# Merging of the in-block attention levels into `blocks`: per-level predicated copies and the level-to-PSUM-bank assignment

A Trainium2 kernel in raw Bass, reviewed for correctness before it was run.

## The reference

~~~python
import numpy as np
import jax
import jax.numpy as jnp
def _softmax(x, axis=-1):
    return jax.nn.softmax(x, axis=axis)
def _gelu(x):
    return jax.nn.gelu(x, approximate=True)
def _silu(x):
    return jax.nn.silu(x)
def _sigmoid(x):
    return jax.nn.sigmoid(x)
def _layernorm(x, axis=-1, eps=1e-05):
    m = jnp.mean(x, axis=axis, keepdims=True)
    v = jnp.var(x, axis=axis, keepdims=True)
    return (x - m) / jnp.sqrt(v + eps)
def _scatter_add(tgt, idx, src, axis=0):
    return tgt.at[idx].add(src)
def _segment_sum(src, seg, n):
    return jax.ops.segment_sum(src, seg, n)
kernel_name = 'mk_decoder_preln_d1_seqx_r4_79855b'
def setup_inputs(seed: int=0):
    np.random.seed(seed)
    _w = jnp.asarray
    def _rec_inputs():
        import jax
        import jax.numpy as jnp
        _rk = jax.random.key(seed)
        x = -0.0003929 + 0.9999 * jax.random.normal(jax.random.fold_in(_rk, 1), (16, 128, 256), jnp.float32)
        _lenS = 128 - jax.random.randint(jax.random.fold_in(_rk, 7), (16,), 0, max(1, 128 // 4) + 1, jnp.int32)
        _lenS2 = 128 - jax.random.randint(jax.random.fold_in(_rk, 8), (16,), 0, max(1, 128 // 4) + 1, jnp.int32)
        _ctx_1024P = jax.random.normal(jax.random.fold_in(_rk, 11), (16, 16, 256), jnp.float32)
        _ctx_1024c = jax.random.dirichlet(jax.random.fold_in(_rk, 511), 0.3 * jnp.ones((16,), jnp.float32), (16, 128))
        _ctx_1024t = jnp.einsum('bsk,bkd->bsd', _ctx_1024c, _ctx_1024P)
        _ctx_1024t = _ctx_1024t * jax.lax.rsqrt(jnp.mean(jnp.square(_ctx_1024t)) + 1e-12) * 0.953939
        ctx_1024 = 2.81802e-05 + 1.00001 * (_ctx_1024t + 0.3 * jax.random.normal(jax.random.fold_in(_rk, 611), (16, 128, 256), jnp.float32))
        return (x, ctx_1024)
    x, ctx_1024 = _rec_inputs()
    def _L0_attn_setup():
        import jax, jax.numpy as jnp
        import numpy as np
        B, T, D = (4, 512, 256)
        H, DK, DV = (8, 128, 128)
        def _l2norm(u, eps=1e-12):
            n = jnp.sqrt(jnp.sum(u * u, axis=-1, keepdims=True))
            return u / jnp.maximum(n, eps)
        key = jax.random.key(seed)
        ks = jax.random.split(key, 6)
        s = 0.02
        x = jax.random.normal(ks[0], (B, T, D), dtype=jnp.float32)
        Wq = jax.random.normal(ks[1], (D, H * DK), dtype=jnp.float32) * s
        Wk = jax.random.normal(ks[2], (D, H * DK), dtype=jnp.float32) * s
        Wv = jax.random.normal(ks[3], (D, H * DV), dtype=jnp.float32) * s
        Wg = jax.random.normal(ks[4], (D, H * DK), dtype=jnp.float32) * s
        Wo = jax.random.normal(ks[5], (H * DV, D), dtype=jnp.float32) * s
        return {'x': x, 'Wq': Wq, 'Wk': Wk, 'Wv': Wv, 'Wg': Wg, 'Wo': Wo}
    _L0_attn_all = _L0_attn_setup()
    _L0_attn_in = {k: v for k, v in _L0_attn_all.items() if k in ('Wq', 'Wk', 'Wv', 'Wg', 'Wo')}
    del _L0_attn_all
    def _L0_xattn_setup():
        import jax, jax.numpy as jnp
        import numpy as np
        B, S, T = (8, 512, 512)
        D_SRC, D_TGT = (256, 256)
        key = jax.random.key(seed)
        k1, k2, k3 = jax.random.split(key, 3)
        X_src = jax.random.normal(k1, (B, S, D_SRC), dtype=jnp.float32)
        X_tgt = jax.random.normal(k2, (B, T, D_TGT), dtype=jnp.float32)
        W = jax.random.normal(k3, (D_SRC, D_TGT), dtype=jnp.float32) * (1.0 / np.sqrt(D_TGT))
        return {'X_src': X_src, 'X_tgt': X_tgt, 'W': W}
    _L0_xattn_all = _L0_xattn_setup()
    _L0_xattn_in = {k: v for k, v in _L0_xattn_all.items() if k in ('W',)}
    del _L0_xattn_all
    def _L0_ffn_setup():
        import jax, jax.numpy as jnp
        import numpy as np
        TOP_K = 2
        key = jax.random.key(seed)
        ks = jax.random.split(key, 6)
        B, S, D, BN, E = (32, 512, 256, 64, 8)
        return {'x': jax.random.normal(ks[0], (B, S, D), dtype=jnp.float32), 'gate_w': jax.random.normal(ks[1], (E, D), dtype=jnp.float32) * 0.02, 'down_w': jax.random.normal(ks[2], (E, BN, D), dtype=jnp.float32) * 0.02, 'down_b': jax.random.normal(ks[3], (E, BN), dtype=jnp.float32) * 0.02, 'up_w': jax.random.normal(ks[4], (E, D, BN), dtype=jnp.float32) * 0.02, 'up_b': jax.random.normal(ks[5], (E, D), dtype=jnp.float32) * 0.02}
    _L0_ffn_all = _L0_ffn_setup()
    _L0_ffn_in = {k: v for k, v in _L0_ffn_all.items() if k in ('gate_w', 'down_w', 'down_b', 'up_w', 'up_b')}
    del _L0_ffn_all
    return {'x': x, 'ctx_1024': ctx_1024, 'L0_attn_Wq': _L0_attn_in['Wq'], 'L0_attn_Wk': _L0_attn_in['Wk'], 'L0_attn_Wv': _L0_attn_in['Wv'], 'L0_attn_Wg': _L0_attn_in['Wg'], 'L0_attn_Wo': _L0_attn_in['Wo'], 'L0_xattn_W': _L0_xattn_in['W'], 'L0_ffn_gate_w': _L0_ffn_in['gate_w'], 'L0_ffn_down_w': _L0_ffn_in['down_w'], 'L0_ffn_down_b': _L0_ffn_in['down_b'], 'L0_ffn_up_w': _L0_ffn_in['up_w'], 'L0_ffn_up_b': _L0_ffn_in['up_b']}
def reference(x, ctx_1024, L0_attn_Wq, L0_attn_Wk, L0_attn_Wv, L0_attn_Wg, L0_attn_Wo, L0_xattn_W, L0_ffn_gate_w, L0_ffn_down_w, L0_ffn_down_b, L0_ffn_up_w, L0_ffn_up_b):
    import jax
    import jax.numpy as jnp
    def _L0_attn_ref(x, Wq, Wk, Wv, Wg, Wo):
        import jax, jax.numpy as jnp
        import numpy as np
        B, T, D = (4, 512, 256)
        H, DK, DV = (8, 128, 128)
        def _l2norm(u, eps=1e-12):
            n = jnp.sqrt(jnp.sum(u * u, axis=-1, keepdims=True))
            return u / jnp.maximum(n, eps)
        Bb, Tt, _ = x.shape
        q = _l2norm((x @ Wq).reshape(Bb, Tt, H, DK))
        k = _l2norm((x @ Wk).reshape(Bb, Tt, H, DK))
        v = (x @ Wv).reshape(Bb, Tt, H, DV)
        alpha = jax.nn.sigmoid(x @ Wg).reshape(Bb, Tt, H, DK)
        def step(S, qkva):
            q_t, k_t, v_t, a_t = qkva
            S = a_t[..., None] * S + k_t[..., None] * v_t[:, :, None, :]
            o_t = jnp.einsum('bhkv,bhk->bhv', S, q_t)
            return (S, o_t)
        S0 = jnp.zeros((Bb, H, DK, DV), dtype=x.dtype)
        xs = (q.swapaxes(0, 1), k.swapaxes(0, 1), v.swapaxes(0, 1), alpha.swapaxes(0, 1))
        _, o = jax.lax.scan(step, S0, xs)
        o = o.swapaxes(0, 1).reshape(Bb, Tt, H * DV)
        return o @ Wo
    def _L0_xattn_ref(X_src, X_tgt, W):
        import jax, jax.numpy as jnp
        import numpy as np
        B, S, T = (8, 512, 512)
        D_SRC, D_TGT = (256, 256)
        X_tgt_proj = jnp.einsum('btd,sd->bts', X_tgt, W)
        scores = jnp.einsum('bsd,btd->bst', X_src, X_tgt_proj)
        alpha = jax.nn.softmax(scores, axis=-1)
        return jnp.einsum('bst,btd->bsd', alpha, X_tgt)
    def _L0_ffn_ref(x, gate_w, down_w, down_b, up_w, up_b):
        import jax, jax.numpy as jnp
        import numpy as np
        TOP_K = 2
        pooled = x.mean(axis=1)
        gate = jax.nn.softmax(pooled @ gate_w.T, axis=-1)
        top_w, top_i = jax.lax.top_k(gate, TOP_K)
        top_w = top_w / (top_w.sum(axis=-1, keepdims=True) + 1e-08)
        Wd = down_w[top_i]
        bd = down_b[top_i]
        Wu = up_w[top_i]
        bu = up_b[top_i]
        h = jax.nn.gelu(jnp.einsum('bsd,bkcd->bksc', x, Wd) + bd[:, :, None, :], approximate=False)
        h = h * top_w[:, :, None, None]
        out = jnp.einsum('bksc,bkdc->bsd', h, Wu)
        out = out + (top_w[:, :, None] * bu).sum(axis=1)[:, None, :]
        return out
    x = x + _L0_attn_ref(_layernorm(x, axis=-1), L0_attn_Wq, L0_attn_Wk, L0_attn_Wv, L0_attn_Wg, L0_attn_Wo)
    x = x + _L0_xattn_ref(_layernorm(x, axis=-1), ctx_1024, L0_xattn_W)
    x = x + _L0_ffn_ref(_layernorm(x, axis=-1), L0_ffn_gate_w, L0_ffn_down_w, L0_ffn_down_b, L0_ffn_up_w, L0_ffn_up_b)
    return x
_drawn_inputs = setup_inputs
def setup_inputs(seed=0):
    import zlib
    import numpy as np
    out = dict(_drawn_inputs(seed))
    spreads = {}
    factors = {'L0_attn_Wg': 22.992,
     'L0_ffn_gate_w': 4.259,
     'L0_ffn_down_w': 4.481,
     'L0_ffn_down_b': 8.0,
     'L0_ffn_up_w': 4.363,
     'L0_ffn_up_b': 5.885}
    for name, (base, spread) in spreads.items():
        noise = np.random.default_rng([zlib.crc32(name.encode()), seed]).standard_normal(out[name].shape)
        drawn = base * np.exp(spread * noise) if base else spread * noise
        out[name] = jnp.asarray(drawn.astype(out[name].dtype))
    for name, factor in factors.items():
        out[name] = (out[name] * factor).astype(out[name].dtype)
    return out
~~~

## The kernel before

This version failed with a data race:

~~~text
RaceCondition: Single-core race (core 0)
WRITE(blocks) without proper synchronization with prior op WRITE(blocks) which is DVE instruction #31, but this WRITE is only synchronized with DVE instructions through #27.
Prior Instruction I-1335 : DVE CopyPredicated out=[dt.float32@blocks_set:[[256, 128], [1, 128]]] in=[dt.uint32@owned_set:[[768, 128], [1, 128]], dt.float32@bank_lo_set:[[512, 128], [1, 128]]] 
Current Instruction I-1336 : DVE CopyPredicated out=[dt.float32@blocks_set:[[256, 128], [1, 128]]] in=[dt.uint32@owned_set+128:[[768, 128], [1, 128]], dt.float32@bank_lo_set+128:[[512, 128], [1, 128]]] 
~~~

Parts that the change does not touch are left out, as marked.

~~~python
from contextlib import ExitStack
import numpy as np
import concourse.bass as bass
from concourse import mybir
P = 128
F32 = mybir.dt.float32
F32R = mybir.dt.float32r
U32 = mybir.dt.uint32
ALU = mybir.AluOpType
ACT = mybir.ActivationFunctionType
AX = mybir.AxisListType.X
LN_EPS = 1e-5
NORM_EPS = 1e-12
TOPW_EPS = 1e-8
LEVELS = 7
BLOCK = 32
OUTER = LEVELS - 1
INNER = 5
def shape_constants(sequences):
    ident = np.eye(P, dtype=np.float32)
    s = np.arange(P)[:, None] % BLOCK
    t = np.arange(BLOCK)[None, :]
    owned = [s == t] + [((s >> (l + 1)) == (t >> (l + 1))) & ((s >> l) % 2 == 0) & ((t >> l) % 2 == 1)
                        for l in range(INNER)]
    owned = np.stack([np.tile(m, (1, sequences)) for m in owned], axis=1).astype(np.float32)
    experts = np.broadcast_to(np.arange(8, dtype=np.float32), (P, 8)).copy()
    return ident, owned, experts
def decoder_kernel(nc, x, ctx, ctxT, wq, wk, wv, wg, wo, xwT, gateT, downT, down_b, up, up_b,
                   ident_c, owned_c, experts_c, out):
    B, T, D = x.shape
    H = wq.shape[1] // P
    KC = D // P
    GB = 4
    NG = B // GB
    N = GB * T
    E = gateT.shape[1]
    EJ = downT.shape[1] // P
    assert T == P and D == 256 and N == 512 and E == 8
    with ExitStack() as stack:
        def sb(name, shape, dt=F32):
            return stack.enter_context(nc.sbuf_tensor(name, shape, dt))
        def bank(name):
            return stack.enter_context(nc.psum_tensor(name, [P, 512], F32))
        def sem(name):
            return stack.enter_context(nc.semaphore(name))
        HI, LO = 0, 1
# ... lines 47 to 56 left out
        N_IN = GB * BLOCK
        owned = sb("owned", [P, 1 + INNER, N_IN])
        experts = sb("experts", [P, E])
        ones = sb("ones", [P, 1])
# ... lines 61 to 82 left out
        v_sb = sb("v_sb", [P, 2, GB, P])
        blocks = sb("blocks", [P, 2, GB, BLOCK])
        attnT = sb("attnT", [P, GB, T])
        o_sb = sb("o_sb", [P, GB, P])
# ... lines 87 to 99 left out
        top_val = sb("top_val", [P, GB, 8])
        top_idx = sb("top_idx", [P, GB, 8], U32)
        top_num = sb("top_num", [P, GB, 8])
        is_first = sb("is_first", [P, GB, E])
# ... lines 104 to 119 left out
        DOWN = 4
        bank_q, bank_k, bank_gv, bank_lo, bank_hi, bank_o, tail0, tail1 = (
            bank(n) for n in ("bank_q", "bank_k", "bank_gv", "bank_lo", "bank_hi", "bank_o", "tail0", "tail1"))
        tails = (tail0, tail1)
        w_hi, w_split, xT_hi = sem("w_hi"), sem("w_split"), sem("xT_hi")
# ... lines 125 to 128 left out
        ident_in, consts_set = sem("ident_in"), sem("consts_set")
        g_mm, q_mm, k_mm, v_mm, norm_mm, level_mm, o_mm, oT_mm = (
            sem(n) for n in ("g_mm", "q_mm", "k_mm", "v_mm", "norm_mm", "level_mm", "o_mm", "oT_mm"))
        tail_mm = (sem("tail_mm0"), sem("tail_mm1"))
        tail_free = (sem("tail_free0"), sem("tail_free1"))
        alpha_set, q_set, k_set, oT_set, attnT_set = (
            sem(n) for n in ("alpha_set", "q_set", "k_set", "oT_set", "attnT_set"))
        gate_exp_set = sem("gate_exp_set")
        self_set, v_raw_set = sem("self_set"), sem("v_raw_set")
        level0_set, decayed, span_set, masked, blocks_set, norm_sq_set, v_set, o_set = (
            sem(n) for n in ("level0_set", "decayed", "span_set", "masked", "blocks_set", "norm_sq_set",
                             "v_set", "o_set"))
        ln_stat, ln_var, ln_out = sem("ln_stat"), sem("ln_var"), sem("ln_out")
        ln_rstd, rnorm_set, x_res_set = sem("ln_rstd"), sem("rnorm_set"), sem("x_res_set")
        half_mm, half_out, half_row, half_rstd = (
            (sem(n + "0"), sem(n + "1")) for n in ("half_mm", "half_out", "half_row", "half_rstd"))
        row_stat, max_set, pooled_set, gated_set, gate_max_set, logits_set, small, weighted = (
            sem(n) for n in ("row_stat", "max_set", "pooled_set", "gated_set", "gate_max_set", "logits_set",
                             "small", "weighted"))
        (XT0, XT1, WO0, WO1, X2T0, X2T1, SCORES, PT, AV0, AV1, X3T0, X3T1,
         GATE, H0, H1, H2, H3, WT, KEY0, UPA, UPB, KEY1) = range(22)
        def fills(i, f):
            if isinstance(i, int) and i == 0:
                return 0 if f <= XT1 else 1
            left_out = 0
            if isinstance(i, int) and i == NG:
                left_out = 7 if f == UPB else 6
            return 11 * i - 9 + f // 2 - left_out
        def norms_done(i, k):
            if isinstance(i, int) and i == 0:
                return 0
            return 3 * i - 2 + k
        (MM_WO, MM_X2T, MM_SCORES, MM_PT, MM_AV, MM_X3T) = range(1, 7)
        (TO_X2T, TO_PROBS, TO_PT, TO_X3T) = range(1, 5)
        (AT_MID, AT_STATS, AT_MEAN, AT_VAR, AT_XN, AT_MAX, AT_NEG_MAX, AT_RSUM,
         AT_MID2, AT_STATS2, AT_MEAN2, AT_VAR2, AT_XN2, AT_POOLED, AT_X3T) = range(1, 16)
        half_bank = ((bank_k, bank_q), (bank_lo, bank_hi))
        def positive(engine, s, value):
            if not isinstance(value, int) or value > 0:
                engine.wait_ge(s, value)
        def view(tensor, start, dims):
            whole = tensor[:]
            return bass.AP(whole.tensor, whole.offset + start, [list(whole.ap[0])] + dims)
        SMALL = 11
        N_W, N_C = 16 * 6, 16 * 2
        block = stack.enter_context(nc.Block())
        @block.sync
        def _(sp):
            def load_x(i):
                sp.dma_start(x_next[:], x[bass.ts(i, GB)].rearrange("b t d -> t b d")).then_inc(x_in, 16)
            def load_ctxT(i):
                for c in range(KC):
                    sp.dma_start(ctxT_sb[:, c], ctxT[bass.ts(i, GB), P * c:P * c + P].rearrange("b p t -> p b t")
                                 ).then_inc(ctxT_in, 16)
            def load_ctx(i):
                sp.dma_start(ctx_sb[:], ctx[bass.ts(i, GB)].rearrange("b t d -> t b d")).then_inc(ctx_in, 16)
            load_x(0)
            sp.dma_start(ident[:], ident_c).then_inc(ident_in, 16)
            for dst, src, s in ((stage_g, wg, wg_in), (stage_q, wq, wq_in), (stage_k, wk, wk_in),
                                (stage_v, wv, wv_in)):
                sp.dma_start(dst.rearrange("p (c n) -> p c n", c=KC),
                             src.rearrange("(c p) n -> p c n", p=P)).then_inc(s, 16)
            for dst, src in ((owned, owned_c), (experts, experts_c)):
                sp.dma_start(dst[:], src).then_inc(c_in, 16)
            load_ctxT(0)
            load_ctx(0)
            sp.dma_start(wo_sb[:], wo.rearrange("(h p) n -> p h n", p=P)).then_inc(w_in, 16)
            for dst, src in ((xw_sb, xwT), (gate_sb, gateT)):
# ... lines 197 to 205 left out
            def store(i):
                ended = isinstance(i, int) and i == NG
                for f in (UPB, UPA if ended else KEY1):
                    sp.wait_ge(tail_free[f % 2], fills(i, f) + 1)
                sp.dma_start(out[bass.ts(i - 1, GB)].rearrange("b t d -> t b d"), out_sb[:]).then_inc(out_free, 16)
            def body(i, last):
                sp.wait_ge(tail_mm[1], fills(i, XT1))
                load_ctxT(i)
                if not last:
                    sp.wait_ge(x_res_set, i + 1)
                    sp.wait_ge(ln_out, norms_done(i, 0) + 1)
# ... lines 217 to 226 left out
        def _(pool):
            nc.gpsimd.memset(neg_half[:], -0.5)
            nc.gpsimd.memset(ones[:], 1.0)
            nc.gpsimd.memset(out_sb[:], 0.0).then_inc(out_free, 16)
            nc.gpsimd.memset(blocks[:], 0.0)
            nc.gpsimd.memset(attnT[:], 0.0).then_inc(consts_set, 1)
            pool.wait_ge(consts_set, 1)
            def ln_power(i, k):
                pool.wait_ge(ln_var, norms_done(i, k) + 1)
                positive(pool, ln_out, norms_done(i, k))
                nc.gpsimd.tensor_tensor(rstd[:], var_eps[:], neg_half[:, 0:GB], ALU.pow).then_inc(ln_rstd, 1)
            def keep_x(i):
                pool.wait_ge(x_in, 16 * (i + 1))
                if not (isinstance(i, int) and i == 0):
                    for f in (WO0, WO1):
                        pool.wait_ge(tail_free[f % 2], fills(i, f) + 1)
                nc.gpsimd.tensor_tensor(pool_scratch[:], neg_half[:, 0:1], neg_half[:, 0:1], ALU.mult)
                nc.gpsimd.tensor_copy(x_res[:], x_next[:]).then_inc(x_res_set, 1)
            def reciprocal_norms(n, par):
                pool.wait_ge(norm_sq_set, n + 1)
                if not (isinstance(n, int) and n < 2):
                    pool.wait_ge(v_set, n - 1)
                    pool.wait_ge(o_set, n - 1)
# ... lines 250 to 252 left out
            def q_decayed(n, par):
                pool.wait_ge(q_set, n + 1)
                pool.wait_ge(alpha_set, n + 1)
                if not (isinstance(n, int) and n < 2):
                    pool.wait_ge(level_mm, LEVELS * (n - 1))
                nc.gpsimd.tensor_tensor(qk_dec[:, par, 0], q_raw[:, par], alpha[:, par], ALU.mult).then_inc(level0_set, 1)
            def v_scaled(i, h):
                n, par = i * H + h, h % 2
                pool.wait_ge(v_raw_set, i * H + h // 2 * 2 + 2)
                pool.wait_ge(rnorm_set, n + 1)
                if not (isinstance(n, int) and n < 2):
                    pool.wait_ge(o_mm, n - 1)
                nc.gpsimd.tensor_tensor(v_sb[:, par], v_raw[:, h // 2 % 2, :, par],
# ... lines 266 to 273 left out
            def body(i, tail, last=False):
# ... lines 275 to 278 left out
                for h in range(H):
# ... lines 280 to 288 left out
                    if h < H - 1:
                        reciprocal_norms(i * H + h + 1, (h + 1) % 2)
                        v_scaled(i, h + 1)
                if not last:
                    ln_power(i + 1, 0)
            ln_power(0, 0)
# ... lines 295 to 298 left out
            for z, step in ((0, 1), (1, 1), (0, 2), (1, 2)):
                pool.wait_ge(half_row[z], AT_VAR if step == 1 else AT_VAR2)
                nc.gpsimd.tensor_tensor(rstd[:, 2 * z:2 * z + 2], var_eps[:, 2 * z:2 * z + 2], neg_half[:, 0:2],
                                        ALU.pow).then_inc(half_rstd[z], 1)
# ... lines 303 to 305 left out
        def _(act):
            def head_in(n, par, hook):
                hook("first")
                act.wait_ge(g_mm, n + 1)
                if not (isinstance(n, int) and n < 2):
                    act.wait_ge(level_mm, LEVELS * (n - 1))
                nc.scalar.activation(alpha[:, par], bank_gv[:], ACT.Sigmoid).then_inc(alpha_set, 1)
                hook("alpha")
# ... lines 314 to 319 left out
            def v_out(i, m):
                pair, half = m // 2, m % 2
                act.wait_ge(v_mm, i * H + m + 1)
                positive(act, v_set, i * H + 2 * pair - 2)
                nc.scalar.copy(v_raw[:, pair % 2, 2 * half:2 * half + 2],
                               bank_gv[:].rearrange("p (b h v) -> p b h v", b=2, h=2)).then_inc(v_raw_set, 1)
            def oT_out(n, h):
                act.wait_ge(oT_mm, n + 1)
                nc.scalar.copy(oT_sb[:, h], bank_o[:]).then_inc(oT_set, 1)
            def expand(n, par):
                positive(act, o_mm, n)
                act.wait_ge(level_mm, LEVELS * (n + 1))
                near = bank_q[:, 0:GB * BLOCK].rearrange("p (b t) -> p b t", b=GB)
                far = bank_q[:, GB * BLOCK:3 * GB * BLOCK].rearrange("p (b t) -> p b t", b=GB)
                for lo in (0, 2 * BLOCK):
                    nc.scalar.copy(attnT[lo:lo + BLOCK, :, lo + BLOCK:lo + 2 * BLOCK], near[lo:lo + BLOCK])
                nc.scalar.copy(attnT[0:T // 2, :, T // 2:T], far[0:T // 2])
                act.wait_ge(blocks_set, n + 1)
                for r in range(T // BLOCK):
                    lo = BLOCK * r
                    last = nc.scalar.copy(attnT[lo:lo + BLOCK, :, lo:lo + BLOCK], blocks[lo:lo + BLOCK, par])
                last.then_inc(attnT_set, 1)
            def tail_to(dst, i, f):
                act.wait_ge(tail_mm[f % 2], fills(i, f) + 1)
# ... lines 344 to 351 left out
            def tail_part(i, s, place):
# ... lines 353 to 375 left out
                if at == (6, "first"):
                    gelu(i, H3)
                if at == (6, "last") and not (isinstance(i, int) and i == NG):
                    keys_out(i, KEY0)
            def split_weights(k):
# ... lines 381 to 383 left out
            def xnT_upper(i):
                if not (isinstance(i, int) and i == 0):
                    act.wait_ge(v_mm, i * H)
                for c in range(KC):
                    act.wait_ge(tail_mm[c], fills(i, XT0 + c) + 1)
                    nc.scalar.copy(xnT[:, HI, c], tails[c][:]).then_inc(xT_hi, 1)
            def body(i, tail, last=False):
# ... lines 391 to 395 left out
                for h in range(H):
# ... lines 397 to 402 left out
                    if h + 2 < H:
                        v_out(i, h + 2)
                    if not tail and h == H - 2:
                        split_weights(DOWN)
                    if h == H - 1:
                        if not tail:
                            keys_out(i, KEY0)
                        keys_out(i, KEY1)
                        if not last:
                            xnT_upper(i + 1)
                    expand(n, h % 2)
# ... lines 414 to 427 left out
            def half_rows(z, step):
                act.wait_ge(half_mm[z], MM_X2T if step == TO_X2T else MM_X3T)
                dst = x2T if step == TO_X2T else x3T[:, HI]
                nc.scalar.copy(dst[:, :, 2 * T * z:2 * T * z + 2 * T],
                               half_bank[z][1][:].rearrange("p (c n) -> p c n", c=KC)).then_inc(half_out[z], 1)
# ... lines 433 to 455 left out
        def _(dve):
            def wait_first(s, value):
                dve.wait_ge(s, value)
                nc.vector.memset(scratch[:], 0.0)
            def ln_stats(i, k, src, half=None):
                for b in range(GB) if half is None else (2 * half, 2 * half + 1):
                    last = nc.vector.bn_stats(stats[:, b], src[:, b])
                if half != 0:
                    last.then_inc(ln_stat, 1)
            def ln_variance(i, k):
                base = norms_done(i, k)
                wait_first(ln_stat, 2 * base + 1)
                for b in range(GB):
                    last = nc.vector.bn_aggr(mean_var[:, b], stats[:, b])
                last.then_inc(ln_stat, 1)
                dve.wait_ge(ln_stat, 2 * base + 2)
                nc.vector.tensor_scalar(var_eps[:], mean_var[:, :, 1], LN_EPS, None, ALU.add).then_inc(ln_var, 1)
            def ln_normalize(i, k, src):
                dve.wait_ge(ln_rstd, norms_done(i, k) + 1)
                if k > 0:
                    f = (None, XT1, X2T1)[k]
                    if not (isinstance(i, int) and i == NG and k == 1):
                        dve.wait_ge(tail_mm[1], fills(i, f) + 1)
                for b in range(GB):
                    last = nc.vector.tensor_scalar(xn[:, b], src[:, b], mean_var[:, b, 0:1], rstd[:, b:b + 1],
                                                   ALU.subtract, ALU.mult)
                last.then_inc(ln_out, 1)
            def decay(n, par, l):
                w = 2 ** (l - 1)
                m = N // (2 * w)
                src = spans if l > 1 else alpha
                off = (0 if l > 1 else par * N) + (0 if l < 3 else 2 * (N // 2 - N // 2 ** (l - 1)))
                pair = view(qk_dec, par * 2 * N + w, [[N - w, 2], [2 * w, m], [1, w]])
                other = view(src, off, [[1, 2], [2, m], [0, w]])
                dve.wait_ge(level_mm, LEVELS * n + l)
                dve.wait_ge(k_set, n + 1) if l == 1 else dve.wait_ge(span_set, 5 * n + l - 1)
                dve.wait_ge(level0_set, n + 1) if l == 1 else dve.wait_ge(decayed, OUTER * n + l - 1)
                nc.vector.tensor_tensor(pair, pair, other, ALU.mult).then_inc(decayed, 1)
                if l < LEVELS - 1:
                    to = 2 * (N // 2 - N // 2 ** l)
                    nc.vector.tensor_tensor(spans[:, to:to + m], view(src, off, [[2, m]]),
                                            view(src, off + 1, [[2, m]]), ALU.mult).then_inc(span_set, 1)
            def mask(n, par, half):
                slots = range(0, 4) if half == 0 else range(4, 6)
                if half == 0 and not (isinstance(n, int) and n < 2):
                    dve.wait_ge(attnT_set, n - 1)
                wait_first(level_mm, LEVELS * n + (3 if half == 0 else 5))
                for slot in slots:
                    of_bank = (bank_lo, bank_hi)[half][:, N_IN * (slot - slots[0]):N_IN * (slot - slots[0]) + N_IN]
                    last = nc.vector.copy_predicated(blocks[:, par].rearrange("p b t -> p (b t)"),
                                                     owned[:, slot].bitcast(U32), of_bank)
                    if slot == 3:
                        last.then_inc(masked, 1)
                if half == 1:
                    last.then_inc(blocks_set, 1)
            def squares_in(n):
                dve.wait_ge(norm_mm, n + 1)
                positive(dve, rnorm_set, n)
                nc.vector.tensor_tensor(self_diag[:].rearrange("p (a b) t -> p a (b t)", a=2),
                                        bank_k[:, 0:2 * N_IN].rearrange("p (a m) -> p a m", a=2),
                                        owned[:, 0:1].broadcast_to([P, 2, N_IN]), ALU.mult).then_inc(self_set, 1)
                dve.wait_ge(self_set, 2 * n + 1)
                nc.vector.tensor_reduce(self_sq[:], self_diag[:], AX, ALU.add).then_inc(self_set, 1)
                dve.wait_ge(self_set, 2 * n + 2)
                nc.vector.tensor_scalar(norm_sq[:].rearrange("p a b -> p (a b)"), self_sq[:],
                                        NORM_EPS * NORM_EPS, None, ALU.max).then_inc(norm_sq_set, 1)
            def o_scaled(n, par):
                dve.wait_ge(o_mm, n + 1)
                positive(dve, oT_mm, n)
                nc.vector.tensor_tensor(o_sb[:], bank_o[:].rearrange("p (b v) -> p b v", b=GB),
                                        rnorm[:, par, 0].unsqueeze(2).broadcast_to([P, GB, P]),
                                        ALU.mult).then_inc(o_set, 1)
            def softmaxed_gate(i, part):
                count = [SMALL * (i - 1) + (0, 5, 9)[part]]
                def link(ins, plain=False):
                    ins.then_inc(small, 1)
                    count[0] = count[0] + 1
                    (wait_first if plain else dve.wait_ge)(small, count[0])
                def wide(a):
                    return a.unsqueeze(2).broadcast_to([P, GB, E])
                if part == 0:
                    dve.wait_ge(gate_exp_set, i)
                    link(nc.vector.tensor_reduce(gate_sum[:], gate_exp[:], AX, ALU.add))
                    link(nc.vector.reciprocal(gate_sum[:], gate_sum[:]))
                    link(nc.vector.tensor_tensor(gate_exp[:], gate_exp[:], wide(gate_sum[:]), ALU.mult), True)
# ... lines 541 to 590 left out
            def weigh(i, j):
# ... lines 592 to 594 left out
                nc.vector.tensor_tensor(hj, hj, weight_col[:, j].unsqueeze(2).broadcast_to([P, GB, T]),
                                        ALU.mult).then_inc(weighted, 1)
            def tail_part(i, s, slot):
                at = (s, slot)
                if at == (0, 1):
                    for f in (WO0, WO1):
                        dve.wait_ge(tail_free[f % 2], fills(i, f) + 1)
                if s == 0 and slot in (1, 2):
                    ln_stats(i, 1, x_mid, slot - 1)
                if at == (0, 3):
                    ln_variance(i, 1)
# ... lines 606 to 621 left out
                if at == (3, 1):
                    for f in (AV0, AV1):
                        dve.wait_ge(tail_free[f % 2], fills(i, f) + 1)
                if s == 3 and slot in (1, 2):
                    ln_stats(i, 2, x_mid, slot - 1)
                if at == (3, 3):
                    ln_variance(i, 2)
                if at == (3, 6):
                    ln_normalize(i, 2, x_mid)
                if s == 4 and slot in (3, 5):
                    c = (slot - 3) // 2
                    dve.wait_ge(x3T_hi, KC * (i - 1) + c + 1)
                    nc.vector.tensor_reduce(pooled[:, c],
                                            tails[c][:].rearrange("p (b t) -> p b t", b=GB), AX,
                                            ALU.add).then_inc(pooled_set, 1)
                if s == 4 and slot in (4, 6):
                    c = (slot - 4) // 2
                    nc.vector.tensor_tensor(x3T[:, LO, c], tails[c][:], x3T[:, HI, c].bitcast(F32),
                                            ALU.subtract).then_inc(tail_free[c], 1)
# ... lines 641 to 652 left out
                if at == (5, 6):
                    softmaxed_gate(i, 0)
                if s == 6 and slot in (1, 2):
                    softmaxed_gate(i, slot)
                if at == (7, 0):
                    dve.wait_ge(tail_mm[1], fills(i, WT) + 1)
# ... lines 659 to 666 left out
                parts, whole = staged[k]
                upper = parts[:, HI].bitcast(F32).rearrange("p c n -> p (c n)")
                nc.vector.tensor_tensor(parts[:, LO].rearrange("p c n -> p (c n)"), whole, upper,
                                        ALU.subtract).then_inc(w_split, 1)
            def xnT_lower(i):
                for c in range(KC):
                    dve.wait_ge(xT_hi, KC * i + c + 1)
                    nc.vector.tensor_tensor(xnT[:, LO, c], tails[c][:], xnT[:, HI, c].bitcast(F32),
                                            ALU.subtract).then_inc(tail_free[c], 1)
            def next_x(i, slot):
                if slot == 1:
                    dve.wait_ge(x_in, 16 * (i + 1))
                if slot in (1, 2):
                    ln_stats(i, 0, x_next, slot - 1)
                if slot == 3:
                    ln_variance(i, 0)
                if slot == 4:
                    ln_normalize(i, 0, x_next)
            def body(i, tail, last=False):
                if tail:
                    o_scaled(i * H - 1, (H - 1) % 2)
                squares_in(i * H)
                if tail:
                    residual(i)
                for h in range(H):
                    n, par, more = i * H + h, h % 2, h < H - 1
                    if tail:
                        tail_part(i, h, 0)
                    for l in range(1, LEVELS):
                        decay(n, par, l)
                        if l == 3:
                            mask(n, par, 0)
                        if l == 5 and h > 0:
                            o_scaled(n - 1, 1 - par)
                        if l == 6 and not tail and h == H - 2:
                            split_weights(DOWN)
                        if l == 6 and not more and not last:
                            xnT_lower(i + 1)
                        if l == 6:
                            mask(n, par, 1)
                        if l == 6 and more:
                            squares_in(n + 1)
                        if tail:
                            tail_part(i, h, l)
                        if not more and not last:
                            next_x(i + 1, l)
            for slot in range(1, 5):
                next_x(0, slot)
            split_weights(0)
            xnT_lower(0)
            for k in range(1, 4):
                split_weights(k)
            dve.wait_ge(c_in, N_C)
            body(0, False)
            dve.wait_ge(w_in, N_W)
            with dve.Fori(1, NG - 1) as i:
                body(i, True)
            body(NG - 1, True, last=True)
            o_scaled(NG * H - 1, (H - 1) % 2)
            def done(ins, z):
                ins.then_inc(half_row[z], 1)
            def half_mid(z, step):
                dve.wait_ge(half_mm[z], MM_WO if step == AT_MID else MM_AV)
                two = slice(2 * z, 2 * z + 2)
                if step == AT_MID:
                    dve.wait_ge(x_res_set, NG)
                    done(nc.vector.tensor_tensor(x_mid[:, two], half_bank[z][0][:].rearrange("p (b d) -> p b d", b=2),
                                                 x_res[:, two], ALU.add), z)
                else:
                    dve.wait_ge(half_row[z], AT_RSUM)
                    for m in range(2):
# ... lines 738 to 794 left out
            for s in range(5, H):
                if s == H - 1:
                    for j in range(EJ // 2, EJ):
                        weigh(NG, j)
                for slot in range(LEVELS):
                    tail_part(NG, s, slot)
        @block.tensor
        def _(pe):
            mm = nc.tensor.matmul
            PARTS = ((HI, HI), (HI, LO), (LO, HI))
            def project(w, dst, h):
                for c in range(KC):
                    for k, (a, b) in enumerate(PARTS):
                        last = mm(dst[:], w[:, a, c, P * h:P * h + P], xnT[:, b, c], start=(c == 0 and k == 0),
                                  stop=(c == KC - 1 and k == 2))
                return last
            def project_g(i, h):
                n = i * H + h
                positive(pe, v_raw_set, n + (1 if h > 0 else 0))
                project(wg_sb, bank_gv, h).then_inc(g_mm, 1)
            def project_q(n, h):
                positive(pe, attnT_set, n - (1 if h > 0 else 0))
                project(wq_sb, bank_q, h).then_inc(q_mm, 1)
            def project_k(n, h):
                positive(pe, norm_sq_set, n)
                project(wk_sb, bank_k, h).then_inc(k_mm, 1)
            def project_v(i, m):
                pair, half = m // 2, m % 2
                if m != 1:
                    pe.wait_ge(alpha_set, i * H + max(m, 1))
                else:
                    pe.wait_ge(v_raw_set, i * H + 1)
                for k in range(2):
                    b = 2 * half + k
                    for c in range(KC):
                        for part, (a, w) in enumerate(PARTS):
                            last = mm(bank_gv[:, 2 * P * k:2 * P * k + 2 * P], xnT[:, a, c, T * b:T * b + T],
                                      wv_sb[:, w, c, 2 * P * pair:2 * P * pair + 2 * P],
                                      start=(c == 0 and part == 0), stop=(c == KC - 1 and part == 2))
                last.then_inc(v_mm, 1)
            def norms(n, par):
                pe.wait_ge(q_set, n + 1)
                pe.wait_ge(k_set, n + 1)
                block_products(bank_k, 0, q_raw[:, par], q_raw[:, par])
                block_products(bank_k, 1, qk_dec[:, par, 1], qk_dec[:, par, 1]).then_inc(norm_mm, 1)
            def block_products(dst, slot, left, right):
                for b in range(GB):
                    for r in range(T // BLOCK):
                        at = T * b + BLOCK * r
                        to = slot * GB * BLOCK + b * BLOCK
                        last = mm(dst[BLOCK * r:BLOCK * r + BLOCK, to:to + BLOCK], left[:, at:at + BLOCK],
                                  right[:, at:at + BLOCK], start=True, stop=True)
                return last
            def level(n, par, l, more):
                q, k = qk_dec[:, par, 0], qk_dec[:, par, 1]
                if l > 0:
                    pe.wait_ge(decayed, OUTER * n + l)
                if l == 0:
                    pe.wait_ge(level0_set, n + 1)
                    pe.wait_ge(k_set, n + 1)
                    pe.wait_ge(q_set, n + 1)
                    positive(pe, masked, n)
                    positive(pe, blocks_set, n)
                    block_products(bank_lo, 0, k, q_raw[:, par])
                    last = block_products(bank_lo, 1, k, q)
                elif l < 3:
                    last = block_products(bank_lo, l + 1, k, q)
                elif l < INNER:
                    last = block_products(bank_hi, l - 3, k, q)
                else:
                    if l == INNER:
                        pe.wait_ge(q_set, n + (2 if more else 1))
                    w = 2 ** l
                    for b in range(GB):
                        for s in range(0, T, 2 * w):
                            at, to = T * b + s, (0 if l == INNER else GB * BLOCK) + w * b
                            last = mm(bank_q[s:s + w, to:to + w], k[:, at:at + w], q[:, at + w:at + 2 * w],
                                      start=True, stop=True)
                last.then_inc(level_mm, 1)
            def attend(n, par):
                positive(pe, oT_set, n)
                pe.wait_ge(attnT_set, n + 1)
                pe.wait_ge(v_set, n + 1)
                for b in range(GB):
                    last = mm(bank_o[:, P * b:P * b + P], attnT[:, b], v_sb[:, par, b], start=True, stop=True)
                last.then_inc(o_mm, 1)
            def attend_transposed(n):
                pe.wait_ge(o_set, n + 1)
                for b in range(GB):
                    last = nc.tensor.transpose(bank_o[:, P * b:P * b + P], o_sb[:, b], ident[:])
                last.then_inc(oT_mm, 1)
            def fill(i, f):
                positive(pe, tail_free[f % 2], fills(i, f))
                return tails[f % 2]
            def transposed(i, f0):
                for c in range(KC):
                    dst = fill(i, f0 + c)
                    for b in range(GB):
                        last = nc.tensor.transpose(dst[:, T * b:T * b + T], xn[:, b, P * c:P * c + P], ident[:])
# ... lines 894 to 933 left out
            def tail_part(i, s, l):
                at = (s, l)
                if at == (1, 1) or at == (4, 1):
                    pe.wait_ge(ln_out, norms_done(i, 1 if s == 1 else 2) + 1)
                    transposed(i, X2T0 if s == 1 else X3T0)
                if at == (1, 3):
                    pe.wait_ge(tail_free[0], fills(i, X2T0) + 1)
# ... lines 941 to 962 left out
                if at == (5, 1):
                    if not (isinstance(i, int) and i == NG):
                        pe.wait_ge(tail_free[0], fills(i, X3T0) + 1)
                    hidden_units(i, H0)
# ... lines 967 to 973 left out
                if at == (5, 6):
                    for f in (H1, H2, H3):
                        hidden_units(i, f)
                if at == (6, 5) and not (isinstance(i, int) and i == NG):
                    cross_keys(i, KEY0)
                if at == (6, 6):
# ... lines 980 to 987 left out
            def body(i, tail, first=False, last=False):
# ... lines 989 to 1011 left out
                for h in range(H):
                    n, par, more = i * H + h, h % 2, h < H - 1
                    up = tail and not more
                    for l in range(LEVELS):
                        level(n, par, l, more)
                        if l == 6 and h > 0:
# ... lines 1018 to 1032 left out
                        if up and l in (0, 1, 2, 4):
                            up_projection(i, min(l, 3))
                        if not (tail or more) and l == 0:
                            pe.wait_ge(w_in, N_W)
                            cross_keys(i, KEY0)
                        if not more and l == (5 if tail else 2):
                            cross_keys(i, KEY1)
                        if l == 5 and not (more or last):
                            normalized(i + 1)
            pe.wait_ge(ident_in, 16)
# ... lines 1043 to 1055 left out
            def half_transposed(z, step):
                pe.wait_ge(half_row[z], AT_XN if step == MM_X2T else AT_XN2)
                for c in range(KC):
                    for m in range(2):
# ... lines 1060 to 1116 left out
def kernel(x, ctx_1024, L0_attn_Wq, L0_attn_Wk, L0_attn_Wv, L0_attn_Wg, L0_attn_Wo, L0_xattn_W,
# ... lines 1118 to 1120 left out
    E, BN, D = L0_ffn_down_w.shape
# ... lines 1122 to 1137 left out
    args = [nc.dram_tensor(name, a.shape, mybir.dt.from_np(a.dtype), kind="ExternalInput").ap()
            for name, a in arrays.items()]
    out = nc.dram_tensor("out_dram", x.shape, F32, kind="ExternalOutput").ap()
# ... lines 1141 to 1144 left out
~~~

## The change

The in-block part of the decayed attention matrix is assembled in `blocks` from a diagonal product and five level products, each selected by its mask in `owned`. The new version makes one predicated copy per decay step, so that each copy can be waited for, through `masked`, before the next one touches the same bytes. Levels alternate between `bank_lo` and `bank_hi`, so the Vector engine can read one level while the Tensor engine writes the next into the other bank. The diagonal, which stays in slot 0 of `bank_lo`, is merged last and signals `blocks_set`.

~~~diff
--- before.py
+++ after.py
@@ -162,8 +162,10 @@
         (TO_X2T, TO_PROBS, TO_PT, TO_X3T) = range(1, 5)
         (AT_MID, AT_STATS, AT_MEAN, AT_VAR, AT_XN, AT_MAX, AT_NEG_MAX, AT_RSUM,
          AT_MID2, AT_STATS2, AT_MEAN2, AT_VAR2, AT_XN2, AT_POOLED, AT_X3T) = range(1, 16)
         half_bank = ((bank_k, bank_q), (bank_lo, bank_hi))
+        def level_slot(l):
+            return (bank_lo, 1 + l // 2) if l % 2 == 0 else (bank_hi, l // 2)
         def positive(engine, s, value):
             if not isinstance(value, int) or value > 0:
                 engine.wait_ge(s, value)
         def view(tensor, start, dims):
@@ -488,27 +490,25 @@
                 pair = view(qk_dec, par * 2 * N + w, [[N - w, 2], [2 * w, m], [1, w]])
                 other = view(src, off, [[1, 2], [2, m], [0, w]])
                 dve.wait_ge(level_mm, LEVELS * n + l)
                 dve.wait_ge(k_set, n + 1) if l == 1 else dve.wait_ge(span_set, 5 * n + l - 1)
+                if l == 1 and not (isinstance(n, int) and n < 2):
+                    dve.wait_ge(attnT_set, n - 1)
+                if l > 1:
+                    dve.wait_ge(masked, INNER * n + l - 1)
                 dve.wait_ge(level0_set, n + 1) if l == 1 else dve.wait_ge(decayed, OUTER * n + l - 1)
                 nc.vector.tensor_tensor(pair, pair, other, ALU.mult).then_inc(decayed, 1)
                 if l < LEVELS - 1:
                     to = 2 * (N // 2 - N // 2 ** l)
                     nc.vector.tensor_tensor(spans[:, to:to + m], view(src, off, [[2, m]]),
                                             view(src, off + 1, [[2, m]]), ALU.mult).then_inc(span_set, 1)
-            def mask(n, par, half):
-                slots = range(0, 4) if half == 0 else range(4, 6)
-                if half == 0 and not (isinstance(n, int) and n < 2):
-                    dve.wait_ge(attnT_set, n - 1)
-                wait_first(level_mm, LEVELS * n + (3 if half == 0 else 5))
-                for slot in slots:
-                    of_bank = (bank_lo, bank_hi)[half][:, N_IN * (slot - slots[0]):N_IN * (slot - slots[0]) + N_IN]
-                    last = nc.vector.copy_predicated(blocks[:, par].rearrange("p b t -> p (b t)"),
-                                                     owned[:, slot].bitcast(U32), of_bank)
-                    if slot == 3:
-                        last.then_inc(masked, 1)
-                if half == 1:
-                    last.then_inc(blocks_set, 1)
+            def keep_owned(n, par, l):
+                slot = l % OUTER
+                bank_of, at = level_slot(l - 1) if l < OUTER else (bank_lo, 0)
+                of_bank = bank_of[:, N_IN * at:N_IN * at + N_IN]
+                nc.vector.copy_predicated(blocks[:, par].rearrange("p b t -> p (b t)"),
+                                          owned[:, slot].bitcast(U32),
+                                          of_bank).then_inc(masked if l < OUTER else blocks_set, 1)
             def squares_in(n):
                 dve.wait_ge(norm_mm, n + 1)
                 positive(dve, rnorm_set, n)
                 nc.vector.tensor_tensor(self_diag[:].rearrange("p (a b) t -> p a (b t)", a=2),
@@ -693,18 +693,15 @@
                     if tail:
                         tail_part(i, h, 0)
                     for l in range(1, LEVELS):
                         decay(n, par, l)
-                        if l == 3:
-                            mask(n, par, 0)
+                        keep_owned(n, par, l)
                         if l == 5 and h > 0:
                             o_scaled(n - 1, 1 - par)
                         if l == 6 and not tail and h == H - 2:
                             split_weights(DOWN)
                         if l == 6 and not more and not last:
                             xnT_lower(i + 1)
-                        if l == 6:
-                            mask(n, par, 1)
                         if l == 6 and more:
                             squares_in(n + 1)
                         if tail:
                             tail_part(i, h, l)
@@ -852,16 +849,14 @@
                 if l == 0:
                     pe.wait_ge(level0_set, n + 1)
                     pe.wait_ge(k_set, n + 1)
                     pe.wait_ge(q_set, n + 1)
-                    positive(pe, masked, n)
+                    positive(pe, masked, INNER * n)
                     positive(pe, blocks_set, n)
                     block_products(bank_lo, 0, k, q_raw[:, par])
-                    last = block_products(bank_lo, 1, k, q)
-                elif l < 3:
-                    last = block_products(bank_lo, l + 1, k, q)
+                    last = block_products(*level_slot(0), k, q)
                 elif l < INNER:
-                    last = block_products(bank_hi, l - 3, k, q)
+                    last = block_products(*level_slot(l), k, q)
                 else:
                     if l == INNER:
                         pe.wait_ge(q_set, n + (2 if more else 1))
                     w = 2 ** l
~~~

## The check

The check is the build for the chip, then a run in the instruction-level simulator with its race detector on. The run must end, and the outputs must be finite and agree with the reference within bounds. The ways it can end:

A. it passes
B. a data race: two accesses to the same memory (SBUF, PSUM or DRAM) that nothing orders, a PSUM bank conflict among them
C. a semaphore race: a wait that different increments can meet, or an increment or clear that is not ordered with a wait and can change what the wait sees
D. deadlock or hang: instructions wait on each other for ever, whether the build finds the cycle, the simulator stops, or the run times out
E. NaN or inf turns up in an output or on the way
F. wrong values: finite, but they differ from the reference by more than the check allows
G. a read of memory that was never written or still holds another tile's data, or an access out of bounds
H. the build refuses the kernel: no space, an operand or instruction that the hardware rules do not allow, or a check of the builder such as low-precision accumulation
I. the chip stops the program with an error

## The review, before the run

**Write after write on `blocks` (the earlier failure).** `keep_owned` runs once for each `l` in 1..6. For `l > 1`, `decay` first executes `dve.wait_ge(masked, INNER * n + l - 1)`. Copies 1..5 of head n raise `masked` to 5n+1..5n+5, so copy `l` always follows the completion of copy `l-1`. Copy 6 follows the wait for 5n+5. The earlier report shows that program order alone does not cover this hazard; here a semaphore does.

**Reuse of `blocks[:, par]` two heads later.** `decay` at `l == 1` waits `attnT_set >= n-1`. That count comes from the last copy of `expand(n-2)`, which itself waited `blocks_set >= n-1`. Both the ACT read and the old DVE write are therefore ordered. Heads 0 and 1 see only the Pool memset, ordered through `consts_set` and the later `ln_rstd` chain.

**PSUM banks, least trusted place.** The PSUM skill page requires ordering per bank and quadrant, not per column.
- `keep_owned(1)` reads `bank_lo` slot 1 while PE level 1 may write `bank_hi` slot 0.
- Level 2 writes `bank_lo` slot 2 only after `decayed >= 6n+2`. `decay(2)` produces that after waiting `masked >= 5n+1`, so the slot 1 read has ended.
- Level 3 (`bank_hi` 1) follows `masked >= 5n+2`, and level 4 (`bank_lo` 3) follows 5n+3.
- Levels 5 and 6 write `bank_q`, while copies 5 and 6 read `bank_lo` slots 3 and 0.
- The next head's level 0 waits `masked >= INNER * n` and `blocks_set >= n`. Its level 1 write to `bank_hi` inherits that.
- The epilogue reuses `bank_lo` and `bank_hi` after the last `attend`, which waits `attnT_set` and hence `blocks_set`.

**Read after PE write.** `decay(l)` waits `level_mm >= 7n+l`, meaning level `l-1` is complete. `keep_owned(l)` reads exactly level `l-1` through `level_slot(l - 1)`; copy 6 reads the level 0 diagonal.

**Masks and slots.** `slot = l % OUTER` gives 1..5, then 0. `owned` holds the diagonal at 0 and level j at j+1, so they match. Slot 3 ends at column 512, inside the bank. The `start=True` writes of later slots clear bits but not data, so slot 0 survives until copy 6. All four partition quadrants and all 128 columns of each slot are written before being read. The masks are disjoint, so the merge order does not change values.

**Counts.** `masked` reaches 5·32 = 160 and `blocks_set` 32. Only DVE increments them, in order, and nothing clears them. Visible waits use the new scale. An unseen `masked` wait at the old scale could only pass early, with the `attnT_set` chain still covering the epilogue.

**Deadlock.** The `masked` waits in `decay` look back in DVE's own program. The earlier `attnT_set` wait adds no cycle: `level_mm >= 7n+1` already needs `q_set`, and `project_q` for that head already waited `attnT_set >= n-1`, or n for the first head. `keep_owned(6)` now precedes `xnT_lower`, which only releases ACT sooner.

**Builder rules.** The removed `wait_first` kept a wait from standing directly ahead of a predicated copy. In the new order a `tensor_tensor` always stands there, so the property holds. The remaining `scratch` memsets each follow a DVE semaphore increment issued after the previous memset. `block_products(*level_slot(l), k, q)` passes its arguments in the right order.

**Loop form.** Symbolic `n` always takes the guarded waits, which is correct because `i >= 1` there. The integer first and last groups are handled as well.

**Numerics.** The decay factors are unchanged. Level 0 uses q already multiplied by alpha, and each later decay extends both sides by one span.

The residual risk is in the tail and epilogue, which the earlier run never reached because it stopped in the first head.

A 0.77, B 0.10, C 0.02, D 0.04, E 0.01, F 0.03, G 0.01, H 0.02, I 0.00

Forecast: A

## The result

The version passed the check. It also gave the right result on a Trainium2 chip.

## Why

**The earlier race and its cure.** The earlier failure can be counted on the visible Vector instructions:
- group 0's `next_x` slots issue 14, `split_weights(0)` 1, `xnT_lower(0)` 2, the other three splits 3, `squares_in` 3;
- `decay` at l = 1, 2, 3 issues 6, which makes 29;
- the `wait_first` memset is #30 and the first predicated copy #31.

The report names #31 as the unordered prior write and says that its successor was synchronized only through #27. On this count #27 is the `spans` multiply of `decay` at l = 2, the one that `span_set` covers in `decay` at l = 3. So the old loop issued several copies to the same `blocks[:, par]` with no semaphore between them. Issue order on one engine did not count as order.

The new code places one copy in each step. Every step after the first has `dve.wait_ge(masked, INNER * n + l - 1)` ahead of its first multiply. Copies 1 to 5 raise `masked` to 5n+1 through 5n+5, so copy 2 waits for 5n+1 and copy 6 for 5n+5. Without that line the race would remain: the other waits of `decay` at l = 2 (`level_mm`, `span_set`, `decayed`) can all be met before copy 1 has completed. That variant was not run.

**The readers of `blocks`.** Copy 6 alone raises `blocks_set`, and it comes after the five others through the `masked` chain. `expand` waits `act.wait_ge(blocks_set, n + 1)` and so sees all six merged. Two heads later the buffer is written again behind `dve.wait_ge(attnT_set, n - 1)`, raised by the last ACT copy of that earlier head. The wait moved into `decay` at `l == 1`, ahead of copy 1, so it still guards the first write.

**The PSUM banks.** Copies now run between Tensor levels, so the bank layout had to change with them. `level_slot` gives levels 0, 2, 4 to `bank_lo` slots 1, 2, 3 and levels 1, 3 to `bank_hi` slots 0, 1.

For l up to 4, copy l reads level l-1 while `level` l may run, and these lie in opposite banks. For l up to 3, level l+1 returns to the bank that copy l reads. It waits for `decayed` at 6n+l+1, and `decay` raises that only after waiting for `masked` at 5n+l. Copies 5 and 6 read `bank_lo` while levels 5 and 6 write `bank_q`. Had levels 0 to 2 stayed together in `bank_lo`, as before, level 1 could have written that bank while copy 1 read it (not run).

**The diagonal.** Slot 0 of `bank_lo` is now held until copy 6. What protects it from the next head is `positive(pe, blocks_set, n)`, since `masked` at 5n does not include copy 6. As far as the visible lines show, dropping that wait as redundant could let the next level 0 write the bank while copy 6 reads it (not run). Later matmuls into other columns of the bank leave its data in place.

**Indices.** `slot = l % OUTER` gives 1 to 5, then 0. Copy l takes level l-1, whose mask is entry l of `owned`; copy 6 takes the diagonal with entry 0. An index off by one could give finite but wrong values. The passed comparison speaks against that.

**Not settled.** The left-out lines of the tail and the epilogue are known only through the pass. Whether the doubled PE wait on `masked` and `blocks_set` is needed was not tested. It is also not shown why the old code placed a memset between the wait and the copy.

## On a chip

By the PSUM skill page the hardware does not arbitrate when two engines come to one PSUM bank and quadrant together. The run on a Trainium2 chip gave the right result. That the order holds at other timings rests on the semaphore waits in the code, since one good run does not show it.

## The review in hindsight

The forecast was right. Two steps decided it. The first was numbering `masked` as 5n+1 to 5n+5 and matching each value to the wait in the next `decay`. The second was treating the bank alternation as the least trusted place and following each copy against the Tensor level that may run beside it.

The statement that the earlier run "stopped in the first head" was made without a count; counting the visible Vector instructions up to #31 bears it out.

At least one claim went further than the visible code: "The remaining `scratch` memsets each follow a DVE semaphore increment issued after the previous memset." This can be checked for `ln_variance` and the shown part of `softmaxed_gate`, but part of that function is left out. The pass agrees with the claim without proving the reason.

## What to carry to other kernels

When several Vector instructions update the same bytes of one buffer, put before each next one a wait that covers the earlier one's completion, or an explicit drain; the earlier run shows that issue order alone is reported as a race. When such copies are moved between matmuls, recheck the PSUM layout by bank and quadrant, because disjoint columns of one bank do not keep two engines apart. When a semaphore's count per trip changes, rescale its waits, and find out which semaphore now covers the last read of each slot.
